# Moving the clip of the last down-projection weight piece from VectorE to GpSimd, and the hand-over of the ternary weights to TensorE

A Trainium2 kernel in raw Bass, reviewed for correctness before it was run.

## The reference

~~~python
import numpy as np
import jax
import jax.numpy as jnp
def _softmax(x, axis=-1):
    return jax.nn.softmax(x, axis=axis)
def _gelu(x):
    return jax.nn.gelu(x, approximate=True)
def _silu(x):
    return jax.nn.silu(x)
def _sigmoid(x):
    return jax.nn.sigmoid(x)
def _layernorm(x, axis=-1, eps=1e-05):
    m = jnp.mean(x, axis=axis, keepdims=True)
    v = jnp.var(x, axis=axis, keepdims=True)
    return (x - m) / jnp.sqrt(v + eps)
def _scatter_add(tgt, idx, src, axis=0):
    return tgt.at[idx].add(src)
def _segment_sum(src, seg, n):
    return jax.ops.segment_sum(src, seg, n)
kernel_name = 'mk_flamingo_gated_d1_seqx_r8_611814'
def setup_inputs(seed: int=0):
    np.random.seed(seed)
    _w = jnp.asarray
    def _rec_inputs():
        import jax
        import jax.numpy as jnp
        _rk = jax.random.key(seed)
        x = -0.000125 + 0.9999 * jax.random.normal(jax.random.fold_in(_rk, 1), (2, 256, 512), jnp.float32)
        _lenS = 256 - jax.random.randint(jax.random.fold_in(_rk, 7), (2,), 0, max(1, 256 // 4) + 1, jnp.int32)
        _lenS2 = 512 - jax.random.randint(jax.random.fold_in(_rk, 8), (2,), 0, max(1, 512 // 4) + 1, jnp.int32)
        _ctx_4096P = jax.random.normal(jax.random.fold_in(_rk, 11), (2, 16, 512), jnp.float32)
        _ctx_4096c = jax.random.dirichlet(jax.random.fold_in(_rk, 511), 0.3 * jnp.ones((16,), jnp.float32), (2, 512))
        _ctx_4096t = jnp.einsum('bsk,bkd->bsd', _ctx_4096c, _ctx_4096P)
        _ctx_4096t = _ctx_4096t * jax.lax.rsqrt(jnp.mean(jnp.square(_ctx_4096t)) + 1e-12) * 0.953939
        ctx_4096 = -5.72187e-05 + 0.999849 * (_ctx_4096t + 0.3 * jax.random.normal(jax.random.fold_in(_rk, 611), (2, 512, 512), jnp.float32))
        _g = jax.random.normal(jax.random.fold_in(_rk, 9001), (2, 1), jnp.float32)
        _g = jnp.sign(_g) * jnp.maximum(jnp.abs(_g), 1.0) + (_g == 0) * 1.0
        g_xattn = _g[0]
        g_ffn = _g[1]
        return (x, ctx_4096, g_xattn, g_ffn)
    x, ctx_4096, g_xattn, g_ffn = _rec_inputs()
    def _L0_xattn_setup():
        import jax, jax.numpy as jnp
        import numpy as np
        QMIN = 0.0
        QMAX = 255.0
        def fake_quant(x, scale, zp):
            s = scale.reshape(())
            z = zp.reshape(())
            q = jnp.clip(jnp.round(x / s + z), QMIN, QMAX)
            return (q - z) * s
        key = jax.random.key(seed)
        k1, k2 = jax.random.split(key)
        B, M, K, N = (4, 256, 512, 512)
        x1 = jax.random.normal(k1, (B, M, K), dtype=jnp.float32)
        x2 = jax.random.normal(k2, (B, K, N), dtype=jnp.float32)
        x1_scale = jnp.full((1,), 8.0 / 255.0, dtype=jnp.float32)
        x1_zp = jnp.full((1,), 128.0, dtype=jnp.float32)
        x2_scale = jnp.full((1,), 8.0 / 255.0, dtype=jnp.float32)
        x2_zp = jnp.full((1,), 128.0, dtype=jnp.float32)
        return {'x1': x1, 'x2': x2, 'x1_scale': x1_scale, 'x1_zp': x1_zp, 'x2_scale': x2_scale, 'x2_zp': x2_zp}
    _L0_xattn_all = _L0_xattn_setup()
    _L0_xattn_in = {k: v for k, v in _L0_xattn_all.items() if k in ('x1_scale', 'x1_zp', 'x2_scale', 'x2_zp')}
    del _L0_xattn_all
    def _L0_ffn_setup():
        import jax, jax.numpy as jnp
        import numpy as np
        def activation_quant(x):
            scale = 127.0 / jnp.clip(jnp.max(jnp.abs(x), axis=-1, keepdims=True), 1e-05, None)
            return jnp.clip(jnp.round(x * scale), -128, 127) / scale
        def weight_quant(w):
            scale = 1.0 / jnp.clip(jnp.mean(jnp.abs(w)), 1e-05, None)
            return jnp.clip(jnp.round(w * scale), -1, 1) / scale
        def bitlinear(x, w):
            xq = x + jax.lax.stop_gradient(activation_quant(x) - x)
            wq = w + jax.lax.stop_gradient(weight_quant(w) - w)
            return jnp.einsum('bsh,oh->bso', xq, wq)
        def relu2(x):
            r = jax.nn.relu(x)
            return r * r
        key = jax.random.key(seed)
        k1, k2, k3, k4 = jax.random.split(key, 4)
        B, S, H, I = (2, 256, 512, 1376)
        return {'x': jax.random.normal(k1, (B, S, H), dtype=jnp.float32), 'w_gate': jax.random.normal(k2, (I, H), dtype=jnp.float32) * 0.02, 'w_up': jax.random.normal(k3, (I, H), dtype=jnp.float32) * 0.02, 'w_down': jax.random.normal(k4, (H, I), dtype=jnp.float32) * 0.02}
    _L0_ffn_all = _L0_ffn_setup()
    _L0_ffn_in = {k: v for k, v in _L0_ffn_all.items() if k in ('w_gate', 'w_up', 'w_down')}
    del _L0_ffn_all
    return {'x': x, 'ctx_4096': ctx_4096, 'g_xattn': g_xattn, 'g_ffn': g_ffn, 'L0_xattn_x1_scale': _L0_xattn_in['x1_scale'], 'L0_xattn_x1_zp': _L0_xattn_in['x1_zp'], 'L0_xattn_x2_scale': _L0_xattn_in['x2_scale'], 'L0_xattn_x2_zp': _L0_xattn_in['x2_zp'], 'L0_ffn_w_gate': _L0_ffn_in['w_gate'], 'L0_ffn_w_up': _L0_ffn_in['w_up'], 'L0_ffn_w_down': _L0_ffn_in['w_down']}
def reference(x, ctx_4096, g_xattn, g_ffn, L0_xattn_x1_scale, L0_xattn_x1_zp, L0_xattn_x2_scale, L0_xattn_x2_zp, L0_ffn_w_gate, L0_ffn_w_up, L0_ffn_w_down):
    import jax
    import jax.numpy as jnp
    def _L0_xattn_ref(x1, x2, x1_scale, x1_zp, x2_scale, x2_zp):
        import jax, jax.numpy as jnp
        import numpy as np
        QMIN = 0.0
        QMAX = 255.0
        def fake_quant(x, scale, zp):
            s = scale.reshape(())
            z = zp.reshape(())
            q = jnp.clip(jnp.round(x / s + z), QMIN, QMAX)
            return (q - z) * s
        q1 = fake_quant(x1, x1_scale, x1_zp)
        q2 = fake_quant(x2, x2_scale, x2_zp)
        return jnp.matmul(q1, q2)
    def _L0_ffn_ref(x, w_gate, w_up, w_down):
        import jax, jax.numpy as jnp
        import numpy as np
        def activation_quant(x):
            scale = 127.0 / jnp.clip(jnp.max(jnp.abs(x), axis=-1, keepdims=True), 1e-05, None)
            return jnp.clip(jnp.round(x * scale), -128, 127) / scale
        def weight_quant(w):
            scale = 1.0 / jnp.clip(jnp.mean(jnp.abs(w)), 1e-05, None)
            return jnp.clip(jnp.round(w * scale), -1, 1) / scale
        def bitlinear(x, w):
            xq = x + jax.lax.stop_gradient(activation_quant(x) - x)
            wq = w + jax.lax.stop_gradient(weight_quant(w) - w)
            return jnp.einsum('bsh,oh->bso', xq, wq)
        def relu2(x):
            r = jax.nn.relu(x)
            return r * r
        gated = relu2(bitlinear(x, w_gate)) * bitlinear(x, w_up)
        return bitlinear(gated, w_down)
    x = x + jnp.tanh(g_xattn[0]) * _L0_xattn_ref(_layernorm(x, axis=-1), ctx_4096, L0_xattn_x1_scale, L0_xattn_x1_zp, L0_xattn_x2_scale, L0_xattn_x2_zp)
    x = x + jnp.tanh(g_ffn[0]) * _L0_ffn_ref(_layernorm(x, axis=-1), L0_ffn_w_gate, L0_ffn_w_up, L0_ffn_w_down)
    return x
_drawn_inputs = setup_inputs
def setup_inputs(seed=0):
    import zlib
    import numpy as np
    out = dict(_drawn_inputs(seed))
    spreads = {}
    factors = {'L0_ffn_w_gate': 8.0, 'L0_ffn_w_up': 8.0, 'L0_ffn_w_down': 8.0}
    for name, (base, spread) in spreads.items():
        noise = np.random.default_rng([zlib.crc32(name.encode()), seed]).standard_normal(out[name].shape)
        drawn = base * np.exp(spread * noise) if base else spread * noise
        out[name] = jnp.asarray(drawn.astype(out[name].dtype))
    for name, factor in factors.items():
        out[name] = (out[name] * factor).astype(out[name].dtype)
    return out
~~~

## The kernel before

This version passed the check below.

~~~python
from contextlib import ExitStack
import concourse.bass as bass
from concourse import mybir
F32 = mybir.dt.float32
BF16 = mybir.dt.bfloat16
F16 = mybir.dt.float16
I16 = mybir.dt.int16
ALU = mybir.AluOpType
ACT = mybir.ActivationFunctionType
AX_X = mybir.AxisListType.X
P = 128
F16_ZERO = 1536.0
ROUND = 1.5 * 2.0**23 + 0x6600
QMID = 128.0
LEVELS = 127.0
LN_EPS = 1e-5
CLIP = 1e-5
def gated_layer(nc, x, ctx, w_gate_t, w_up_t, w_down_t, params, out):
    B, S, H = x.shape
    K = ctx.shape[1]
    I = w_gate_t.shape[1]
    T = B * S // P
    TB = S // P
    C = H // P
    KC = K // P
    NB = -(-I // P)
    LAST = I - (NB - 1) * P
    IP = NB * P
    G = 3
    GW = -(-I // G)
    R = 5
    LOT = 4
    group = [(j * GW, min(I, (j + 1) * GW)) for j in range(G)]
    W_COUNT = float(I * H)
    assert K == H and H == 512 and LAST % 32 == 0 and TB == 2
    TURNS = [(0, 0), (0, 1), (0, 2), (1, 0), (1, 1), (0, 3), (1, 2), (1, 3)]
    WARM = [31, 12, 4, 4]
    out_part = [(t, 0, H) for t in range(T - 1)] + [(T - 1, 0, H // 2), (T - 1, H // 2, H)]
    down_part = [(0, 4), (4, 8), (8, NB)]
    with ExitStack() as stack:
        def sb(name, shape, dt):
            return stack.enter_context(nc.sbuf_tensor(name, shape, dt))
        def psum(name, shape, dt):
            return stack.enter_context(nc.psum_tensor(name, shape, dt))
        def sem(name):
            return stack.enter_context(nc.semaphore(name))
        prm = sb("prm", [P, 6], F32)
        gates = sb("gates", [P, 2], F32)
        inv_s = sb("inv_s", [P, 2], F32)
        mid_z = sb("mid_z", [P, 2], F32)
        neg_d = sb("neg_d", [P, 2], F32)
        c_attn = sb("c_attn", [P, 2], F32)
        c_mid = sb("c_mid", [P, 2], F32)
        c_kdd = sb("c_kdd", [P, 1], F32)
        tok_rest = sb("tok_rest", [P, T], F32)
        xs = sb("xs", [P, T, H], F32)
        xq32 = sb("xq32", [P, T, H], F32)
        xq16 = sb("xq16", [P, T, H], BF16)
        ctx32 = sb("ctx32", [P, B, KC, H], F32)
        ctxq = sb("ctxq", [P, B, KC, H], BF16)
        p1t = sb("p1t", [P, C, T * P], BF16)
        x2t = sb("x2t", [P, C, T * P], BF16)
        wg32 = sb("wg32", [P, C, I], F32)
        wu32 = sb("wu32", [P, C, I], F32)
        wd32 = sb("wd32", [P, NB, H], F32)
        wgq = sb("wgq", [P, C, I], BF16)
        wuq = sb("wuq", [P, C, I], BF16)
        wdq = sb("wdq", [P, NB, H], BF16)
        gated = sb("gated", [P, T, IP], F32)
        prod_t = sb("prod_t", [P, 2, NB, P], BF16)
        unused_root = sb("unused_root", [P, 1], F32)
        eps_c = sb("eps_c", [P, 1], F32)
        round_c = sb("round_c", [P, 1], F32)
        id_bf = sb("id_bf", [P, P], BF16)
        id_f16 = sb("id_f16", [P, P], F16)
        ones_bf = sb("ones_bf", [P, P], BF16)
        ones_32 = sb("ones_32", [P, P], F32)
        zeros = sb("zeros", [P, 512], BF16)
        stats = sb("stats", [P, 2, T, 6], F32)
        mv = sb("mv", [P, 2, T, 2], F32)
        ln = sb("ln", [P, 2, 6, T], F32)
        amax = sb("amax", [P, T], F32)
        isx = sb("isx", [P, T], F32)
        gated_f = sb("gated_f", [P, T], F32)
        gq = sb("gq", [P, 3, T], F32)
        c_out = sb("c_out", [P, T], F32)
        part = sb("part", [P, 3, C], F32)
        wmean = sb("wmean", [P, 3], F32)
        winv = sb("winv", [P, 3], F32)
        w_gu = sb("w_gu", [P, 1], F32)
        k_down = sb("k_down", [P, 1], F32)
        VAR, ROOT, NEG_2_RSTD, SCALE, BIAS, STEP = range(6)
        P_MAX, P_INV, P_SCALE = range(3)
        ring = [psum(f"ring{i}", [P, 512], F32) for i in range(R)]
        bank_t = [psum(f"bank_t{i}", [P, 1024], F16) for i in range(2)]
        bank_o = psum("bank_o", [P, 512], F32)
        col_bank = [bank_o, ring[T]]
        row_bank = ring[T - 1]
        def turned(t, dt):
            return bank_t[t % 2][:].bitcast(dt)[:, 0:C * P]
        prm_in = sem("prm_in")
        x_in = [sem(f"x_in{t}") for t in range(T)]
        ctx_in = [sem(f"ctx_in{i}") for i in range(2 * B)]
        w_in = [[sem(f"w{n}_in{i}") for i in range(C if n < 2 else len(down_part))] for n in range(3)]
        out_done = sem("out_done")
        consts_ready = sem("consts_ready")
        zeros_ready = sem("zeros_ready")
        pool_step = sem("pool_step")
        tanh_ready = sem("tanh_ready")
        prm_ready = sem("prm_ready")
        dve_step = sem("dve_step")
        var_ready = sem("var_ready")
        root_ready = sem("root_ready")
        norm1_ready = sem("norm1_ready")
        x_rounded = sem("x_rounded")
        x_rounded_act = sem("x_rounded_act")
        ctx_rounded_act = sem("ctx_rounded_act")
        ctx_rounded_pool = sem("ctx_rounded_pool")
        ctxq_ready = sem("ctxq_ready")
        xq_ready = sem("xq_ready")
        turned_ready = sem("turned_ready")
        p1t_ready = sem("p1t_ready")
        col_sums = sem("col_sums")
        row_sums = sem("row_sums")
        tok_rest_ready = sem("tok_rest_ready")
        rest_ready = sem("rest_ready")
        x_rest_dve = sem("x_rest_dve")
        x_rest_pool = sem("x_rest_pool")
        attn_ready = sem("attn_ready")
        x1_ready = sem("x1_ready")
        centred = sem("centred")
        x2_rounded = sem("x2_rounded")
        turned2_ready = sem("turned2_ready")
        x2t_ready = sem("x2t_ready")
        part_ready = sem("part_ready")
        total_ready = sem("total_ready")
        winv_ready = sem("winv_ready")
        w_rounded = [sem(f"w{n}_rounded") for n in range(2)]
        w_rounded_pool = [sem(f"w{n}_rounded_pool") for n in range(3)]
        wq_ready = [sem(f"w{n}q_ready") for n in range(3)]
        gate_ready = sem("gate_ready")
        relu_ready = sem("relu_ready")
        square_ready = sem("square_ready")
        last_square_ready = sem("last_square_ready")
        up_ready = sem("up_ready")
        prod_ready = sem("prod_ready")
        pscale_ready = sem("pscale_ready")
        prod_rounded = sem("prod_rounded")
        prod_rounded_dve = sem("prod_rounded_dve")
        prod_turned = sem("prod_turned")
        prod_t_ready = [sem(f"prod_t_ready{h}") for h in range(2)]
        down_ready = sem("down_ready")
        out_ready = sem("out_ready")
        x_dram = x.rearrange("b (t p) h -> p (b t) h", p=P)
        out_dram = out.rearrange("b (t p) h -> p (b t) h", p=P)
        ctx_dram = ctx.rearrange("b (c p) n -> b p c n", p=P)
        gu_dram = [w.rearrange("(c p) i -> c p i", p=P) for w in (w_gate_t, w_up_t)]
        gu_32, gu_q = (wg32, wu32), (wgq, wuq)
        w_q16 = [w[:].bitcast(I16) for w in (wgq, wuq, wdq)]
        def piece(view, n, j):
            if n < 2:
                return view[:, :, group[j][0]:group[j][1]]
            return view[:, down_part[j][0]:down_part[j][1], :]
        def half_ctx(i):
            return i // 2, slice((i % 2) * KC // 2, (i % 2 + 1) * KC // 2)
        def blocks_of_lot(h):
            return (0, LOT) if h == 0 else (LOT, NB)
        round_on = [["dve", "pool", "dve"], ["dve", "pool", "dve"], ["pool", "pool", "pool"]]
        def rounded_before(n, j):
            return round_on[n][:j + 1].count(round_on[n][j])
        def summed(n, i):
            if n < 2:
                return gu_32[n][:, i, :], gu_q[n][:, i, :]
            lo, hi = down_part[i]
            return wd32[:, lo:hi, :], wdq[:, lo:hi, :]
        def landed(n, i):
            return 32 if (n, i) == (2, len(down_part) - 1) else 16
        def turn_of(n, t, j):
            return TURNS.index((n, t)) * G + j
        def turn_of_down(t):
            return 2 * T * G + t - 1
        down_bank = [bank_o] + [ring[turn_of_down(t) % R] for t in range(1, T)]
        block = stack.enter_context(nc.Block())
        @block.sync
        def _(sp):
            for t in range(T):
                sp.dma_start(xs[:, t, :], x_dram[:, t, :]).then_inc(x_in[t], 16)
            for i in range(2 * B):
                b, rows = half_ctx(i)
                sp.dma_start(ctx32[:, b, rows, :], ctx_dram[b][:, rows, :]).then_inc(ctx_in[i], 16)
            for n in range(2):
                for c in range(C):
                    sp.dma_start(gu_32[n][:, c, :], gu_dram[n][c]).then_inc(w_in[n][c], 16)
            full = w_down_t[0:(NB - 1) * P].rearrange("(n p) h -> p n h", p=P)
            for i, (lo, hi) in enumerate(down_part):
                end = min(hi, NB - 1)
                sp.dma_start(wd32[:, lo:end, :], full[:, lo:end, :]).then_inc(w_in[2][i], 16)
            sp.dma_start(wd32[0:LAST, NB - 1, :], w_down_t[(NB - 1) * P:I, :]).then_inc(w_in[2][-1], 16)
            for i, (t, lo, hi) in enumerate(out_part):
                sp.wait_ge(out_ready, i + 1)
                sp.dma_start(out_dram[:, t, lo:hi], xs[:, t, lo:hi]).then_inc(out_done, 16)
            sp.wait_ge(out_done, 16 * len(out_part))
        @block.gpsimd
        def _(pool):
            g = nc.gpsimd
            g.memset(eps_c[:], LN_EPS)
            g.memset(round_c[:], ROUND)
            g.memset(part[:], 0.0)
            g.memset(ones_bf[:], 1.0)
            g.memset(id_bf[:], 0.0)
            g.memset(id_f16[:], 0.0)
            g.memset(ones_32[:], 1.0).then_inc(pool_step, 1)
            pool.wait_ge(pool_step, 1)
            for eye in (id_bf, id_f16):
                last = g.affine_select(out=eye[:], in_=eye[:], compare_op=ALU.not_equal, fill=1.0, base=0,
                                       pattern=[[-1, P]], channel_multiplier=1)
            last.then_inc(pool_step, 1)
            pool.wait_ge(pool_step, 2)
            g.memset(wd32[LAST:P, NB - 1, :], 0.0).then_inc(pool_step, 1)
            pool.wait_ge(pool_step, 3)
            for t in range(T):
                last = g.memset(gated[:, t, I:IP], ROUND)
            last.then_inc(consts_ready, 1)
            pool.wait_ge(prm_ready, 1)
            for i in (1, 3):
                b, rows = half_ctx(i)
                pool.wait_ge(ctx_in[i], 16)
                g.tensor_scalar(ctxq[:, b, rows, :].bitcast(I16), ctx32[:, b, rows, :], inv_s[:, 1:2],
                                neg_d[:, 1:2], ALU.mult, ALU.add).then_inc(ctx_rounded_pool, 1)
            for t in range(1, T):
                pool.wait_ge(rest_ready, t + 1)
                g.tensor_tensor(xs[:, t, :], xs[:, t, :], xq32[:, t, :], ALU.add).then_inc(x_rest_pool, 1)
            for n in range(3):
                pool.wait_ge(winv_ready, n + 1)
                for j in range(len(round_on[n])):
                    if round_on[n][j] == "pool":
                        src, dst = piece((wg32, wu32, wd32)[n], n, j), piece(w_q16[n], n, j)
                        for c in range(0, src.shape[1], 2):
                            end = min(c + 2, src.shape[1])
                            last = g.tensor_scalar(dst[:, c:end, :], src[:, c:end, :], winv[:, n:n + 1], 0.0,
                                                   ALU.mult, ALU.add)
                        last.then_inc(w_rounded_pool[n], 1)
        @block.scalar
        def _(act):
            s = nc.scalar
            act.dma_start(prm[:], params.partition_broadcast(P)).then_inc(prm_in, 16)
            act.wait_ge(prm_in, 16)
            s.activation(gates[:], prm[:, 0:2], ACT.Tanh).then_inc(tanh_ready, 1)
            act.wait_ge(consts_ready, 1)
            s.activation(unused_root[:], eps_c[:], ACT.Sqrt)
            def sum_weights(n, i):
                act.wait_ge(w_in[n][i], landed(n, i))
                src, dst = summed(n, i)
                s.activation(dst, src, ACT.Abs, accum_out=part[:, n, i:i + 1]).then_inc(part_ready, 1)
            def round_ctx(i):
                b, rows = half_ctx(i)
                act.wait_ge(ctx_in[i], 16)
                s.activation(ctxq[:, b, rows, :].bitcast(I16), ctx32[:, b, rows, :], ACT.Identity,
                             bias=neg_d[:, 1:2], scale=inv_s[:, 1:2]).then_inc(ctx_rounded_act, 1)
            def zero_point_rest(t):
                act.wait_ge(col_sums, t // TB + 1)
                act.wait_ge(tok_rest_ready, t // TB + 1)
                s.activation(xq32[:, t, :], col_bank[t // TB][:], ACT.Identity, bias=tok_rest[:, t:t + 1],
                             scale=c_mid[:, 0:1]).then_inc(rest_ready, 1)
            def centre(b):
                act.wait_ge(var_ready, b + 2)
                sl = slice(b * TB, (b + 1) * TB)
                s.activation(ln[:, 1, ROOT, sl], ln[:, 1, VAR, sl], ACT.Sqrt).then_inc(root_ready, 1)
                for t in range(b * TB, (b + 1) * TB):
                    s.activation(xq32[:, t, :], xs[:, t, :], ACT.Identity,
                                 bias=ln[:, 1, BIAS, t:t + 1]).then_inc(centred, 1)
            def gate_relu(t):
                for j, (lo, hi) in enumerate(group):
                    act.wait_ge(gate_ready, t * G + j + 1)
                    s.activation(gated[:, t, lo:hi], ring[turn_of(0, t, j) % R][:, 0:hi - lo],
                                 ACT.Relu).then_inc(relu_ready, 1)
            def gate_square(t):
                act.wait_ge(relu_ready, (t + 1) * G)
                s.activation(gated[:, t, 0:I], gated[:, t, 0:I], ACT.Square).then_inc(square_ready, 1)
            def last_square(j):
                lo, hi = group[j]
                act.wait_ge(relu_ready, (T - 1) * G + j + 1)
                s.activation(gated[:, T - 1, lo:hi], gated[:, T - 1, lo:hi],
                             ACT.Square).then_inc(last_square_ready, 1)
            def round_product(t):
                act.wait_ge(pscale_ready, t + 1)
                s.activation(gated[:, t, 0:I], gated[:, t, 0:I], ACT.Identity,
                             bias=round_c[:], scale=gq[:, P_SCALE, t:t + 1]).then_inc(prod_rounded, 1)
            def keep_product(t, h):
                act.wait_ge(prod_turned, 2 * t + h + 1)
                if h == 0 and t >= 2:
                    act.wait_ge(down_ready, t - 1)
                lo, hi = blocks_of_lot(h)
                s.activation(prod_t[:, t % 2, lo:hi, :],
                             bank_t[h][:, 0:(hi - lo) * P].rearrange("p (n q) -> p n q", q=P),
                             ACT.Copy, bias=-F16_ZERO).then_inc(prod_t_ready[h], 1)
            act.wait_ge(var_ready, 1)
            s.activation(ln[:, 0, ROOT, :], ln[:, 0, VAR, :], ACT.Sqrt).then_inc(root_ready, 1)
            act.wait_ge(prm_ready, 1)
            round_ctx(0)
            act.wait_ge(norm1_ready, 1)
            for t in range(TB, T):
                s.activation(xq16[:, t, :].bitcast(I16), xs[:, t, :], ACT.Identity,
                             bias=ln[:, 0, BIAS, t:t + 1],
                             scale=ln[:, 0, SCALE, t:t + 1]).then_inc(x_rounded_act, 1)
            round_ctx(2)
            zero_point_rest(0)
            zero_point_rest(1)
            sum_weights(0, 0)
            zero_point_rest(2)
            zero_point_rest(3)
            sum_weights(0, 1)
            centre(0)
            sum_weights(0, 2)
            sum_weights(0, 3)
            sum_weights(1, 0)
            sum_weights(1, 1)
            centre(1)
            sum_weights(1, 2)
            sum_weights(1, 3)
            gate_relu(0)
            sum_weights(2, 0)
            gate_square(0)
            gate_relu(1)
            gate_relu(2)
            sum_weights(2, 1)
            sum_weights(2, 2)
            gate_square(1)
            gate_square(2)
            gate_relu(3)
            round_product(0)
            last_square(0)
            keep_product(0, 0)
            keep_product(0, 1)
            last_square(1)
            round_product(1)
            last_square(2)
            keep_product(1, 0)
            keep_product(1, 1)
            round_product(2)
            keep_product(2, 0)
            keep_product(2, 1)
            keep_product(T - 1, 0)
        @block.vector
        def _(dve):
            v = nc.vector
            steps = [0]
            def mark(ins):
                steps[0] += 1
                ins.then_inc(dve_step, 1)
                return steps[0]
            def link(ins):
                dve.wait_ge(dve_step, mark(ins))
            def steps_with(between):
                between = list(between)
                def step(ins):
                    n = mark(ins)
                    if between:
                        between.pop(0)()
                    dve.wait_ge(dve_step, n)
                return step
            def stats_of(m, t):
                return mark(v.bn_stats(stats[:, m, t, :], xs[:, t, :]))
            v.memset(zeros[:], 0.0).then_inc(zeros_ready, 1)
            for t in range(TB):
                dve.wait_ge(x_in[t], 16)
                stats_of(0, t)
            dve.wait_ge(prm_in, 16)
            v.reciprocal(inv_s[:], prm[:, 2:4])
            v.tensor_scalar(neg_d[:], prm[:, 4:6], -QMID, None, ALU.add)
            mids = mark(v.tensor_scalar(mid_z[:], prm[:, 4:6], -1.0, QMID, ALU.mult, ALU.add))
            s1s2 = mark(v.tensor_scalar(c_attn[:, 0:1], prm[:, 2:3], prm[:, 3:4], None, ALU.mult))
            dve.wait_ge(dve_step, mids)
            v.tensor_scalar(c_kdd[:], mid_z[:, 0:1], mid_z[:, 1:2], float(K), ALU.mult,
                            ALU.mult).then_inc(prm_ready, 1)
            dve.wait_ge(tanh_ready, 1)
            dve.wait_ge(dve_step, s1s2)
            c_done = mark(v.tensor_tensor(c_attn[:, 1:2], c_attn[:, 0:1], gates[:, 0:1], ALU.mult))
            for t in range(TB, T):
                dve.wait_ge(x_in[t], 16)
                last = stats_of(0, t)
            dve.wait_ge(dve_step, c_done)
            v.tensor_scalar(c_mid[:], mid_z[:], c_attn[:, 1:2], None, ALU.mult)
            v.tensor_tensor(c_kdd[:], c_kdd[:], c_attn[:, 1:2], ALU.mult)
            dve.wait_ge(dve_step, last)
            for t in range(T):
                last = v.bn_aggr(mv[:, 0, t, :], stats[:, 0, t, :])
            link(last)
            def newton(m, sl, between=()):
                w = ln[:, m, :, sl]
                between = list(between)
                step = steps_with(between[:4])
                step(v.reciprocal(w[:, ROOT], w[:, ROOT]))
                step(v.tensor_tensor(w[:, NEG_2_RSTD], w[:, VAR], w[:, ROOT], ALU.mult))
                step(v.tensor_tensor(w[:, NEG_2_RSTD], w[:, NEG_2_RSTD], w[:, ROOT], ALU.mult))
                step(v.scalar_tensor_tensor(out=w[:, NEG_2_RSTD], in0=w[:, NEG_2_RSTD], scalar=3.0,
                                            in1=w[:, ROOT], op0=ALU.subtract, op1=ALU.mult))
                for work in between[4:]:
                    work()
            every = slice(0, T)
            v.tensor_scalar(ln[:, 0, VAR, :], mv[:, 0, :, 1], LN_EPS, None, ALU.add).then_inc(var_ready, 1)
            dve.wait_ge(root_ready, 1)
            newton(0, every, [lambda: v.tensor_scalar(ln[:, 0, STEP, :], mv[:, 0, :, 0], inv_s[:, 0:1], 0.5,
                                                      ALU.mult, ALU.mult)])
            v.tensor_scalar(ln[:, 0, SCALE, :], ln[:, 0, NEG_2_RSTD, :], inv_s[:, 0:1], -0.5, ALU.mult, ALU.mult)
            link(v.tensor_tensor(ln[:, 0, STEP, :], ln[:, 0, STEP, :], ln[:, 0, NEG_2_RSTD, :], ALU.mult))
            v.tensor_scalar(ln[:, 0, BIAS, :], ln[:, 0, STEP, :], neg_d[:, 0:1], None,
                            ALU.add).then_inc(norm1_ready, 1)
            dve.wait_ge(norm1_ready, 1)
            def round_x(t):
                v.tensor_scalar(xq16[:, t, :].bitcast(I16), xs[:, t, :], ln[:, 0, SCALE, t:t + 1],
                                ln[:, 0, BIAS, t:t + 1], ALU.mult, ALU.add).then_inc(x_rounded, 1)
            def clip_x(t):
                if t < TB:
                    dve.wait_ge(x_rounded, t + 1)
                else:
                    dve.wait_ge(x_rounded_act, t - TB + 1)
                v.tensor_scalar(xq16[:, t, :], xq16[:, t, :].bitcast(I16), -QMID, QMID - 1.0, ALU.max,
                                ALU.min).then_inc(xq_ready, 1)
            def clip_ctx(i):
                b, rows = half_ctx(i)
                dve.wait_ge((ctx_rounded_act, ctx_rounded_pool)[i % 2], i // 2 + 1)
                v.tensor_scalar(ctxq[:, b, rows, :], ctxq[:, b, rows, :].bitcast(I16), -QMID, QMID - 1.0,
                                ALU.max, ALU.min).then_inc(ctxq_ready, 1)
            def keep_p1t(t):
                dve.wait_ge(turned_ready, t + 1)
                v.tensor_copy(p1t[:, :, t * P:(t + 1) * P],
                              turned(t, BF16).rearrange("p (c q) -> p c q", q=P)).then_inc(p1t_ready, 1)
            def token_rest(b):
                dve.wait_ge(row_sums, b + 1)
                sl = slice(b * TB, (b + 1) * TB)
                v.tensor_scalar(tok_rest[:, sl], row_bank[:, sl], c_mid[:, 1:2], c_kdd[:], ALU.mult,
                                ALU.add).then_inc(tok_rest_ready, 1)
            def add_rest(t):
                dve.wait_ge(rest_ready, t + 1)
                v.tensor_tensor(xs[:, t, :], xs[:, t, :], xq32[:, t, :], ALU.add).then_inc(x_rest_dve, 1)
            def first_residual(t):
                dve.wait_ge(attn_ready, t + 1)
                if t == 0:
                    dve.wait_ge(x_rest_dve, 1)
                else:
                    dve.wait_ge(x_rest_pool, t)
                v.scalar_tensor_tensor(out=xs[:, t, :], in0=ring[t][:], scalar=c_attn[:, 1:2],
                                       in1=xs[:, t, :], op0=ALU.mult, op1=ALU.add).then_inc(x1_ready, 1)
            def x1_stats(t):
                dve.wait_ge(x1_ready, t + 1)
                return stats_of(1, t)
            def x1_moments(b, stats_done):
                sl = slice(b * TB, (b + 1) * TB)
                dve.wait_ge(dve_step, stats_done)
                for t in range(b * TB, (b + 1) * TB):
                    last = v.bn_aggr(mv[:, 1, t, :], stats[:, 1, t, :])
                link(last)
                v.tensor_scalar(ln[:, 1, BIAS, sl], mv[:, 1, sl, 0], -1.0, None, ALU.mult)
                v.tensor_scalar(ln[:, 1, VAR, sl], mv[:, 1, sl, 1], LN_EPS, None, ALU.add).then_inc(var_ready, 1)
            def x1_amax(t):
                dve.wait_ge(centred, t + 1)
                return mark(v.tensor_reduce(amax[:, t:t + 1], xq32[:, t, :], AX_X, ALU.max,
                                            apply_absolute_value=True))
            def x1_scales(b, between=()):
                sl = slice(b * TB, (b + 1) * TB)
                w = ln[:, 1, :, sl]
                step = steps_with(between)
                step(v.scalar_tensor_tensor(out=w[:, STEP], in0=amax[:, sl], scalar=-0.5, in1=w[:, NEG_2_RSTD],
                                            op0=ALU.mult, op1=ALU.mult))
                step(v.tensor_scalar(w[:, STEP], w[:, STEP], CLIP, None, ALU.max))
                v.tensor_scalar(isx[:, sl], w[:, STEP], 1.0 / LEVELS, None, ALU.mult)
                step(v.reciprocal(w[:, ROOT], w[:, STEP]))
                step(v.scalar_tensor_tensor(out=w[:, SCALE], in0=w[:, ROOT], scalar=-0.5 * LEVELS,
                                            in1=w[:, NEG_2_RSTD], op0=ALU.mult, op1=ALU.mult))
                for t in range(b * TB, (b + 1) * TB):
                    v.tensor_scalar(xq32[:, t, :], xq32[:, t, :], ln[:, 1, SCALE, t:t + 1], ROUND, ALU.mult,
                                    ALU.add).then_inc(x2_rounded, 1)
            def keep_x2t(t):
                dve.wait_ge(turned2_ready, t + 1)
                v.tensor_scalar(x2t[:, :, t * P:(t + 1) * P],
                                turned(t, F16).rearrange("p (c q) -> p c q", q=P), -F16_ZERO, None,
                                ALU.add).then_inc(x2t_ready, 1)
            def weight_scale(n):
                one = slice(n, n + 1)
                done = []
                def add_parts():
                    dve.wait_ge(total_ready, n + 1)
                    done.append(mark(v.reduce_sum(wmean[:, one], bank_o[:, n * C:(n + 1) * C], AX_X)))
                def mean():
                    dve.wait_ge(dve_step, done[0])
                    done.append(mark(v.tensor_scalar(wmean[:, one], wmean[:, one], 1.0 / W_COUNT, CLIP, ALU.mult,
                                                     ALU.max)))
                def inverse():
                    dve.wait_ge(dve_step, done[1])
                    v.reciprocal(winv[:, one], wmean[:, one]).then_inc(winv_ready, 1)
                return [add_parts, mean, inverse]
            def round_piece(n, j):
                dve.wait_ge(winv_ready, n + 1)
                v.tensor_scalar(piece(w_q16[n], n, j), piece((wg32, wu32, wd32)[n], n, j), winv[:, n:n + 1],
                                0.0, ALU.mult, ALU.add).then_inc(w_rounded[n], 1)
            def clip_piece(n, j):
                by = w_rounded_pool[n] if round_on[n][j] == "pool" else w_rounded[n]
                dve.wait_ge(by, rounded_before(n, j))
                v.tensor_scalar(piece((wgq, wuq, wdq)[n], n, j), piece(w_q16[n], n, j), -1.0, 1.0, ALU.max,
                                ALU.min).then_inc(wq_ready[n], 1)
            for t in range(TB):
                round_x(t)
            for t in range(TB):
                clip_x(t)
            clip_ctx(0)
            for t in range(TB):
                keep_p1t(t)
            clip_ctx(1)
            for t in range(TB, T):
                clip_x(t)
            token_rest(0)
            for t in range(TB, T):
                keep_p1t(t)
            clip_ctx(2)
            clip_ctx(3)
            add_rest(0)
            token_rest(1)
            for t in range(TB):
                first_residual(t)
            for t in range(TB):
                last = x1_stats(t)
            x1_moments(0, last)
            first_residual(2)
            dve.wait_ge(root_ready, 2)
            last = []
            newton(1, slice(0, TB), [lambda: first_residual(3), lambda: last.append(x1_stats(2)),
                                     lambda: x1_amax(0), lambda: last.append(x1_amax(1))])
            dve.wait_ge(dve_step, last[1])
            x1_scales(0, [lambda: last.append(x1_stats(3))] + weight_scale(0))
            x1_moments(1, last[2])
            round_piece(0, 0)
            for t in range(TB):
                keep_x2t(t)
            clip_piece(0, 0)
            dve.wait_ge(root_ready, 3)
            newton(1, slice(TB, T), [lambda: clip_piece(0, 1), lambda: round_piece(0, 2),
                                      lambda: clip_piece(0, 2), lambda: x1_amax(2),
                                      lambda: last.append(x1_amax(3))])
            dve.wait_ge(dve_step, last[3])
            x1_scales(1, weight_scale(1))
            units = [mark(v.tensor_tensor(gated_f[:], isx[:], isx[:], ALU.mult))]
            dve.wait_ge(winv_ready, 2)
            units.append(mark(v.tensor_scalar(w_gu[:], wmean[:, 0:1], wmean[:, 0:1], wmean[:, 1:2], ALU.mult,
                                              ALU.mult)))
            for t in range(TB, T):
                keep_x2t(t)
            round_piece(1, 0)
            dve.wait_ge(dve_step, units[-1])
            units.append(mark(v.scalar_tensor_tensor(out=gated_f[:], in0=gated_f[:], scalar=w_gu[:], in1=isx[:],
                                                     op0=ALU.mult, op1=ALU.mult)))
            clip_piece(1, 0)
            clip_piece(1, 1)
            round_piece(1, 2)
            clip_piece(1, 2)
            dve.wait_ge(dve_step, units[-1])
            def gated_product(t, j):
                lo, hi = group[j]
                dve.wait_ge(up_ready, t * G + j + 1)
                if t == T - 1:
                    dve.wait_ge(last_square_ready, j + 1)
                elif j == 0:
                    dve.wait_ge(square_ready, t + 1)
                v.tensor_tensor(gated[:, t, lo:hi], ring[turn_of(1, t, j) % R][:, 0:hi - lo],
                                gated[:, t, lo:hi], ALU.mult).then_inc(prod_ready, 1)
            def product_amax(t):
                dve.wait_ge(prod_ready, (t + 1) * G)
                return mark(v.tensor_reduce(gq[:, P_MAX, t:t + 1], gated[:, t, 0:I], AX_X, ALU.max,
                                            apply_absolute_value=True))
            def product_scale(t, between):
                one = slice(t, t + 1)
                n = product_amax(t)
                between[0]()
                dve.wait_ge(dve_step, n)
                n = mark(v.tensor_scalar(gq[:, P_MAX, one], gq[:, P_MAX, one], gated_f[:, one], CLIP, ALU.mult,
                                         ALU.max))
                between[1]()
                dve.wait_ge(dve_step, n)
                n = mark(v.reciprocal(gq[:, P_INV, one], gq[:, P_MAX, one]))
                between[2]()
                dve.wait_ge(dve_step, n)
                v.tensor_scalar(gq[:, P_SCALE, one], gq[:, P_INV, one], gated_f[:, one], LEVELS, ALU.mult,
                                ALU.mult).then_inc(pscale_ready, 1)
            def down_factor(t):
                return mark(v.tensor_scalar(c_out[:, t:t + 1], gq[:, P_MAX, t:t + 1], k_down[:, 0:1], None,
                                            ALU.mult))
            def second_residual(i):
                t, lo, hi = out_part[i]
                dve.wait_ge(down_ready, t + 1)
                v.scalar_tensor_tensor(out=xs[:, t, lo:hi], in0=down_bank[t][:, lo:hi], scalar=c_out[:, t:t + 1],
                                       in1=xs[:, t, lo:hi], op0=ALU.mult, op1=ALU.add).then_inc(out_ready, 1)
            for j in range(G):
                gated_product(0, j)
            down_scale = weight_scale(2)
            product_scale(0, [lambda: down_scale[0](),
                              lambda: (down_scale[1](), gated_product(1, 0)),
                              lambda: (down_scale[2](), gated_product(1, 1))])
            gated_product(1, 2)
            dve.wait_ge(winv_ready, 3)
            k_done = mark(v.tensor_scalar(k_down[:], wmean[:, 2:3], gates[:, 1:2], 1.0 / LEVELS, ALU.mult,
                                          ALU.mult))
            product_scale(1, [lambda: (clip_piece(2, 0), gated_product(2, 0)), lambda: gated_product(2, 1),
                              lambda: gated_product(2, 2)])
            clip_piece(2, 1)
            product_scale(2, [lambda: (clip_piece(2, 2), gated_product(3, 0)), lambda: gated_product(3, 1),
                              lambda: gated_product(3, 2)])
            dve.wait_ge(dve_step, k_done)
            product_scale(3, [lambda: down_factor(0), lambda: down_factor(1), lambda: down_factor(2)])
            dve.wait_ge(pscale_ready, T)
            v.tensor_scalar(gated[:, T - 1, 0:I], gated[:, T - 1, 0:I], gq[:, P_SCALE, T - 1:T],
                            ROUND, ALU.mult, ALU.add).then_inc(prod_rounded_dve, 1)
            last = down_factor(3)
            second_residual(0)
            dve.wait_ge(prod_turned, 2 * T)
            dve.wait_ge(down_ready, T - 2)
            v.tensor_scalar(prod_t[:, (T - 1) % 2, LOT:NB, :],
                            bank_t[1][:, 0:(NB - LOT) * P].rearrange("p (n q) -> p n q", q=P),
                            -F16_ZERO, None, ALU.add).then_inc(prod_t_ready[1], 1)
            second_residual(1)
            dve.wait_ge(dve_step, last)
            for i in range(2, len(out_part)):
                second_residual(i)
        @block.tensor
        def _(pe):
            m = nc.tensor
            first_block = [lo for lo, _ in down_part]
            def turn_x(t):
                pe.wait_ge(xq_ready, t + 1)
                if t >= 2:
                    pe.wait_ge(p1t_ready, t - 1)
                o = turned(t, BF16)
                for c in range(C):
                    last = m.transpose(o[:, c * P:(c + 1) * P], xq16[:, t, c * P:(c + 1) * P], id_bf[:])
                last.then_inc(turned_ready, 1)
            def turn_x1(t):
                pe.wait_ge(x2_rounded, t + 1)
                if t >= 2:
                    pe.wait_ge(x2t_ready, t - 1)
                o = turned(t, F16)
                low = xq32[:, t, :].bitcast(F16).rearrange("p (h two) -> p h two", two=2)
                for c in range(C):
                    last = m.transpose(o[:, c * P:(c + 1) * P], low[:, c * P:(c + 1) * P, 0], id_f16[:])
                last.then_inc(turned2_ready, 1)
            def sum_columns(b):
                for c in range(KC):
                    if c % 2 == 0:
                        pe.wait_ge(ctxq_ready, 2 * b + c // 2 + 1)
                    last = m.matmul(col_bank[b][:], ones_bf[:], ctxq[:, b, c, :], start=(c == 0),
                                    stop=(c == KC - 1))
                last.then_inc(col_sums, 1)
            def sum_rows(b):
                for t in range(b * TB, (b + 1) * TB):
                    pe.wait_ge(p1t_ready, t + 1)
                    for c in range(C):
                        last = m.matmul(row_bank[:, t:t + 1], p1t[:, c, t * P:(t + 1) * P],
                                        ones_bf[:, 0:1], start=(c == 0), stop=(c == C - 1))
                last.then_inc(row_sums, 1)
            def attend(t):
                pe.wait_ge(p1t_ready, t + 1)
                if ring[t] is row_bank:
                    pe.wait_ge(tok_rest_ready, B)
                for c in range(KC):
                    last = m.matmul(ring[t][:], p1t[:, c, t * P:(t + 1) * P], ctxq[:, t // TB, c, :],
                                    start=(c == 0), stop=(c == KC - 1))
                last.then_inc(attn_ready, 1)
            def weight_total(n):
                pe.wait_ge(part_ready, (C, 2 * C, 2 * C + len(down_part))[n])
                m.matmul(bank_o[:, n * C:(n + 1) * C], ones_32[:], part[:, n, :], start=True,
                         stop=True).then_inc(total_ready, 1)
            def project(n, t):
                if n == 0:
                    pe.wait_ge(x2t_ready, t + 1)
                for j, (lo, hi) in enumerate(group):
                    turn = turn_of(n, t, j)
                    if turn < R:
                        pe.wait_ge(x1_ready, min(turn + 1, T))
                    else:
                        n0, t0 = TURNS[(turn - R) // G]
                        pe.wait_ge((relu_ready, prod_ready)[n0], t0 * G + (turn - R) % G + 1)
                    if t == 0:
                        pe.wait_ge(wq_ready[n], j + 1)
                    for c in range(C):
                        last = m.matmul(ring[turn % R][:, 0:hi - lo], x2t[:, c, t * P:(t + 1) * P],
                                        gu_q[n][:, c, lo:hi], start=(c == 0), stop=(c == C - 1))
                    last.then_inc((gate_ready, up_ready)[n], 1)
            def turn_product(t):
                if t < T - 1:
                    pe.wait_ge(prod_rounded, t + 1)
                else:
                    pe.wait_ge(prod_rounded_dve, 1)
                low = gated[:, t, :].bitcast(F16).rearrange("p (i two) -> p i two", two=2)
                for h in range(2):
                    if t >= 1:
                        pe.wait_ge(prod_t_ready[h], t)
                    lo, hi = blocks_of_lot(h)
                    for i in range(lo, hi):
                        last = m.transpose(bank_t[h][:, (i - lo) * P:(i - lo + 1) * P],
                                           low[:, i * P:(i + 1) * P, 0], id_f16[:])
                    last.then_inc(prod_turned, 1)
            def down(t, h):
                if t >= 1 and h == 0:
                    n0, t0 = TURNS[(turn_of_down(t) - R) // G]
                    pe.wait_ge((relu_ready, prod_ready)[n0], t0 * G + (turn_of_down(t) - R) % G + 1)
                pe.wait_ge(prod_t_ready[h], t + 1)
                lo, hi = blocks_of_lot(h)
                for i in range(lo, hi):
                    if t == 0 and i in first_block:
                        pe.wait_ge(wq_ready[2], first_block.index(i) + 1)
                    last = m.matmul(down_bank[t][:], prod_t[:, t % 2, i, :], wdq[:, i, :], start=(i == 0),
                                    stop=(i == NB - 1))
                if h == 1:
                    last.then_inc(down_ready, 1)
            def keep_warm(bank, n):
                for _ in range(n):
                    m.matmul(bank[:], zeros[:, 0:P], zeros[:], start=True, stop=True)
            pe.wait_ge(zeros_ready, 1)
            keep_warm(ring[0], WARM[0])
            pe.wait_ge(consts_ready, 1)
            for t in range(TB):
                turn_x(t)
            sum_rows(0)
            for t in range(TB, T):
                turn_x(t)
            sum_columns(0)
            attend(0)
            attend(1)
            sum_rows(1)
            sum_columns(1)
            attend(2)
            attend(3)
            pe.wait_ge(rest_ready, T)
            keep_warm(ring[T], WARM[1])
            weight_total(0)
            keep_warm(ring[T], WARM[2])
            for t in range(TB):
                turn_x1(t)
            keep_warm(ring[T], WARM[3])
            project(0, 0)
            weight_total(1)
            project(0, 1)
            for t in range(TB, T):
                turn_x1(t)
            project(0, 2)
            project(1, 0)
            project(1, 1)
            weight_total(2)
            project(0, 3)
            project(1, 2)
            turn_product(0)
            project(1, 3)
            down(0, 0)
            turn_product(1)
            down(0, 1)
            down(1, 0)
            down(1, 1)
            turn_product(2)
            down(2, 0)
            turn_product(3)
            down(2, 1)
            down(3, 0)
            down(3, 1)
def kernel(x, ctx_4096, g_xattn, g_ffn, L0_xattn_x1_scale, L0_xattn_x1_zp, L0_xattn_x2_scale,
           L0_xattn_x2_zp, L0_ffn_w_gate, L0_ffn_w_up, L0_ffn_w_down):
    import numpy as np
    import concourse.bacc as bacc
    from concourse.bass_utils import run_bass_kernel_spmd
    scalars = [g_xattn, g_ffn, L0_xattn_x1_scale, L0_xattn_x2_scale, L0_xattn_x1_zp, L0_xattn_x2_zp]
    arrays = {
        "x": np.ascontiguousarray(x),
        "ctx": np.ascontiguousarray(ctx_4096),
        "w_gate_t": np.ascontiguousarray(np.asarray(L0_ffn_w_gate).T),
        "w_up_t": np.ascontiguousarray(np.asarray(L0_ffn_w_up).T),
        "w_down_t": np.ascontiguousarray(np.asarray(L0_ffn_w_down).T),
        "params": np.concatenate([np.asarray(a).reshape(1) for a in scalars]),
    }
    nc = bacc.Bacc("TRN2", target_bir_lowering=False, num_devices=1)
    args = [nc.dram_tensor(name, a.shape, mybir.dt.from_np(a.dtype), kind="ExternalInput").ap()
            for name, a in arrays.items()]
    out = nc.dram_tensor("out", arrays["x"].shape, F32, kind="ExternalOutput").ap()
    gated_layer(nc, *args, out)
    return run_bass_kernel_spmd(nc, [arrays], core_ids=[0]).results[0]["out"]
~~~

## The change

The down-projection weights are rounded on GpSimd in three pieces, and VectorE clips each piece to the ternary range before TensorE uses it. VectorE is busy with gated products at that point. The change therefore lets GpSimd clip the third piece itself, right after rounding it, and signal it through the same `wq_ready[2]` count that TensorE already waits on. The clip disappears from the third `product_scale` on VectorE, which shortens the path to the last tile.

~~~diff
--- before.py
+++ after.py
@@ -239,8 +239,11 @@
                             end = min(c + 2, src.shape[1])
                             last = g.tensor_scalar(dst[:, c:end, :], src[:, c:end, :], winv[:, n:n + 1], 0.0,
                                                    ALU.mult, ALU.add)
                         last.then_inc(w_rounded_pool[n], 1)
+            pool.wait_ge(w_rounded_pool[2], len(down_part))
+            g.tensor_scalar(piece(wdq, 2, 2), piece(w_q16[2], 2, 2), -1.0, 1.0, ALU.max,
+                            ALU.min).then_inc(wq_ready[2], 1)
         @block.scalar
         def _(act):
             s = nc.scalar
             act.dma_start(prm[:], params.partition_broadcast(P)).then_inc(prm_in, 16)
@@ -601,9 +604,9 @@
                                           ALU.mult))
             product_scale(1, [lambda: (clip_piece(2, 0), gated_product(2, 0)), lambda: gated_product(2, 1),
                               lambda: gated_product(2, 2)])
             clip_piece(2, 1)
-            product_scale(2, [lambda: (clip_piece(2, 2), gated_product(3, 0)), lambda: gated_product(3, 1),
+            product_scale(2, [lambda: gated_product(3, 0), lambda: gated_product(3, 1),
                               lambda: gated_product(3, 2)])
             dve.wait_ge(dve_step, k_done)
             product_scale(3, [lambda: down_factor(0), lambda: down_factor(1), lambda: down_factor(2)])
             dve.wait_ge(pscale_ready, T)
~~~

## The check

The check is the build for the chip, then a run in the instruction-level simulator with its race detector on. The run must end, and the outputs must be finite and agree with the reference within bounds. The ways it can end:

A. it passes
B. a data race: two accesses to the same memory (SBUF, PSUM or DRAM) that nothing orders, a PSUM bank conflict among them
C. a semaphore race: a wait that different increments can meet, or an increment or clear that is not ordered with a wait and can change what the wait sees
D. deadlock or hang: instructions wait on each other for ever, whether the build finds the cycle, the simulator stops, or the run times out
E. NaN or inf turns up in an output or on the way
F. wrong values: finite, but they differ from the reference by more than the check allows
G. a read of memory that was never written or still holds another tile's data, or an access out of bounds
H. the build refuses the kernel: no space, an operand or instruction that the hardware rules do not allow, or a check of the builder such as low-precision accumulation
I. the chip stops the program with an error

## The review, before the run

**What moved.** `clip_piece(2, 2)` leaves VectorE. GpSimd now ends with `pool.wait_ge(w_rounded_pool[2], len(down_part))`, then clips `wdq[:, 8:11, :]` and increments `wq_ready[2]`.

**GpSimd alone.** `round_on[2]` is all "pool", so `w_rounded_pool[2]` reaches 3, and `len(down_part)` is 3. The wait is met by GpSimd's own earlier increments, so it cannot hang. It also orders the rounding writes before the in-place read.

**The buffer.** `wdq[:, 8:11, :]` is written three times.
- ScalarE writes it first, as scratch of the Abs sum. `part_ready`, `total_ready` and `winv_ready` order that before the rounding.
- GpSimd then writes the rounded int16 and finally the clipped bf16. Each is 2 bytes, with the same addresses in and out.
- Padding rows of block 10 were zeroed in `wd32`, so nothing unwritten is read.

**Operands.** Input and output are SBUF `[128, 3, 512]` with immediate scalars and no PSUM. GpSimd already runs `tensor_scalar` with int16 output here. Numerics match the old clip: integers, max -1, min 1.

**VectorE.** `clip_piece(2, 0)` and `clip_piece(2, 1)` still wait for `w_rounded_pool[2]` at 1 and 2. The third `product_scale` still has three callbacks. No other VectorE step relied on the removed clip.

**Count of `wq_ready[2]`.** Two come from VectorE and one from GpSimd, 3 in total. TensorE's highest wait is 3, so no wait starves.

**Order of `wq_ready[2]`: the least trusted place.** In `down(0, h)` TensorE runs `pe.wait_ge(wq_ready[2], first_block.index(i) + 1)`. It waits for 1 before block 0, 2 before block 4 and 3 before block 8.

Those values identified pieces 0, 1 and 2 only because one in-order engine made all three increments. Now two engines do. The question is whether anything puts GpSimd's increment after VectorE's two.

- GpSimd waits for `winv_ready` at 3 and for its own rounding, and for nothing VectorE does afterwards.
- VectorE's clips wait for GpSimd's rounding of pieces 0 and 1, never for GpSimd's clip.
- VectorE also has other work before its clips. `clip_piece(2, 0)` sits behind `product_amax(1)`. `clip_piece(2, 1)` sits behind `gated_product(2, 0..2)`, which waits for `up_ready` from TensorE's `project(1, 2)`.

GpSimd can therefore legally be first or second. If it is first, the count is 1 while `wdq[:, 0:4, :]` is still unclipped, and TensorE's wait for 1 passes. If it is second, the wait for 2 passes without piece 1. Only the wait for 3 is unambiguous.

**Do other edges rescue it?** `down(0, 0)` also waits for `prod_t_ready[0]` at 1, which comes from ScalarE's `keep_product(0, 0)`. That traces back to `pscale_ready` of tile 0, which precedes both VectorE clips. `project(1, 3)` comes earlier on TensorE and takes ring banks after earlier relus and products. Its bank-reuse waits go up to products of tile 1, or relu of tile 3, and those precede `clip_piece(2, 1)`. No edge covers both clips.

**Contrast with the rest.** Elsewhere, unordered engines have separate semaphores: `x_rest_dve` and `x_rest_pool`, `w_rounded` and `w_rounded_pool`, `prod_rounded` and `prod_rounded_dve`. `prod_t_ready[1]` does mix ScalarE and VectorE. There VectorE's increment follows `prod_turned` at `2 * T`, which TensorE reaches only after waiting for ScalarE's three increments. The new code has no such chain.

In the usual timing GpSimd may well finish last and give right numbers. The detector judges ordering rather than luck, and the ambiguous increment is the direct offence. The unordered read of `wdq` against VectorE's clip is its consequence.

A 6%, B 9%, C 80%, D 1%, E 0%, F 2%, G 0%, H 2%, I 0%.

Forecast: C

## The result

The version failed with a semaphore race.

~~~text
SemaphoreRace: PE (I-873) waits for semaphore $160 w2q_ready >= 2, which can be met by DVE (I-503) (incremented it to 2) and also by Pool (I-131) (incremented it to 3): on hardware the wait may pass after either.
~~~

## Why

**The fault.** The lines added to GpSimd end with `.then_inc(wq_ready[2], 1)`. VectorE still increments the same semaphore in `clip_piece(2, 0)` and `clip_piece(2, 1)`. TensorE's `pe.wait_ge(wq_ready[2], first_block.index(i) + 1)` reads the count as piece numbers: 1 before block 0, 2 before block 4, 3 before block 8. A count names a piece only while the increments come in a fixed order. Before the change one in-order engine made all three.

**What is not ordered.** GpSimd's clip waits for `winv_ready` at 3 and for `w_rounded_pool[2]` at 3, which GpSimd itself raises. VectorE's clips wait for GpSimd's rounding of pieces 0 and 1. Nothing puts GpSimd's increment after `clip_piece(2, 1)`, or the reverse.

**Why the message names the wait for 2.** `down(0, 0)` waits for 1, but TensorE has run `project(1, 3)` before it.
- Its last group is turn 7·3 + 2 = 23, and 23 − 5 = 18 belongs to `TURNS[6]`, which is (1, 2), group 0.
- So TensorE waits for `prod_ready` at 2·3 + 0 + 1 = 7, which is `gated_product(2, 0)`.
- VectorE issues that product right after `clip_piece(2, 0)`, in `lambda: (clip_piece(2, 0), gated_product(2, 0))`.

The first VectorE increment is thus already behind TensorE when it waits for 1. This is read from the code; it fits the message naming 2 and not 1.

Before the wait for 2, in `down(0, 1)`, the nearest chain to VectorE is `turn_product(1)`. It waits for `prod_rounded` at 2, hence `pscale_ready` at 2, hence the end of `product_scale(1)`. `clip_piece(2, 1)` comes just after that, so it is not covered. With one increment certain, either the second VectorE increment or the GpSimd one can make 2.

In the simulated run VectorE "incremented it to 2" and Pool "to 3", the intended order. The tool objects because the other order is allowed. In that order TensorE reads `wdq[:, 4:8, :]` while VectorE may still have to clip it. The wait for 3 needs all three increments and is unambiguous.

**Repair.** None is shown. The smallest the evidence supports is one line before GpSimd's clip, not run:

`pool.wait_ge(wq_ready[2], 2)`

GpSimd's increment is then always the third, and the counts 1 and 2 come from VectorE alone. It adds no cycle: VectorE's two clips wait for GpSimd's rounding, which comes earlier in GpSimd's code, and nothing before them on VectorE depends on GpSimd's clip. It does hold GpSimd's clip back until `clip_piece(2, 1)` is done.

Another form, also not run, gives GpSimd's clip its own semaphore and makes TensorE wait on it at 1 before block 8, leaving 1 and 2 on `wq_ready[2]`. That keeps the overlap, as the kernel does with `x_rest_dve` and `x_rest_pool`. Both cure the ordering rather than quiet the tool.

Removing `clip_piece(2, 2)` from `product_scale(2, ...)` is not itself a fault, and the added `pool.wait_ge(w_rounded_pool[2], len(down_part))` is sound.

**Not settled.** This message is all that is shown, so the output values, any further finding and the gain in time are unknown.

## On a chip

It can go wrong if GpSimd finishes its clip before VectorE's `clip_piece(2, 1)`: TensorE could then pass its wait for 2 and read rounded int16 bits of piece 1 as bf16, where −1 is 0xFFFF, a NaN pattern, and +1 a tiny subnormal. This rests on the code's bitcasts and on the Trainium skill's overview, which says that engines run in parallel and synchronise only through semaphores. How often that order would occur is not shown; in the simulated run GpSimd came last.

## The review in hindsight

The forecast was right. The deciding step was to ask whether "anything puts GpSimd's increment after VectorE's two" and to find no edge either way, although all counts add up to 3.

One step was wrong. The review said of `project(1, 3)`: "Its bank-reuse waits go up to products of tile 1, or relu of tile 3". Turn 23 reuses the bank of turn 18, which is group 0 of (1, 2), so the wait is `prod_ready` at 7, the first product of tile 2. That product follows `clip_piece(2, 0)` on VectorE.

The scenario "the count is 1 while `wdq[:, 0:4, :]` is still unclipped, and TensorE's wait for 1 passes" is therefore closed off. Only the second scenario, the wait for 2 passing without piece 1, remains, and that is the wait the tool named. Working out `turn_of(1, 3, 2) - R` would have shown this. The statement that no edge covers both clips still held.

## What to carry to other kernels

When work moves to another engine and keeps incrementing a shared semaphore, check every wait below the final total, not just the sum. Each partial count must be reachable by one set of increments only, given what the waiter already knows from its earlier waits. If the new producer is not ordered against the old one, give it its own semaphore, with a wait for it in the consumer, or make it wait for the old count, after checking that this wait closes no cycle. A simulated run in the intended order does not show that the order is enforced: here the tool reported the race although VectorE made 2 and Pool made 3.
